# First version of a hand-synchronised relational GNN and GRU kernel: a software pipeline over 64 graphs with lagged gate, normalisation and store stages on five engines

A Trainium2 kernel in raw Bass, reviewed for correctness before it was run.

## The reference

~~~python
import numpy as np
import jax
import jax.numpy as jnp
def _softmax(x, axis=-1):
    return jax.nn.softmax(x, axis=axis)
def _gelu(x):
    return jax.nn.gelu(x, approximate=True)
def _silu(x):
    return jax.nn.silu(x)
def _sigmoid(x):
    return jax.nn.sigmoid(x)
def _layernorm(x, axis=-1, eps=1e-05):
    m = jnp.mean(x, axis=axis, keepdims=True)
    v = jnp.var(x, axis=axis, keepdims=True)
    return (x - m) / jnp.sqrt(v + eps)
def _scatter_add(tgt, idx, src, axis=0):
    return tgt.at[idx].add(src)
def _segment_sum(src, seg, n):
    return jax.ops.segment_sum(src, seg, n)
kernel_name = 'mk_adj_seq_d1_adj_r2_39fcec'
def setup_inputs(seed: int=0):
    np.random.seed(seed)
    _w = jnp.asarray
    def _rec_inputs():
        import jax
        import jax.numpy as jnp
        _gk = jax.random.key(seed)
        x = 0.0003765 + 1 * jax.random.normal(jax.random.fold_in(_gk, 1), (64, 128, 256), jnp.float32)
        _w = (1.0 + jnp.arange(128, dtype=jnp.float32)) ** (-0.5)
        _w = _w / _w.mean()
        _pij = jnp.clip(0.0625 * _w[:, None] * _w[None, :], 0.0, 1.0)
        _a = jax.random.uniform(jax.random.fold_in(_gk, 2), (64, 128, 128)) < _pij
        adj = _a.astype(jnp.int32)
        return (x, adj)
    x, adj = _rec_inputs()
    def _L0_gnn_setup():
        import jax, jax.numpy as jnp
        import numpy as np
        B, N, H, D = (8, 512, 256, 4)
        EPS = 1e-08
        LN_EPS = 1e-05
        def _linear(x, W, b):
            return x @ W.T + b
        key = jax.random.key(seed)
        ks = jax.random.split(key, 20)
        inp = {'adj': jax.random.randint(ks[0], (B, N, N), 0, D + 1, dtype=jnp.int32), 'relative_pos': jax.random.randint(ks[1], (B, N, N), 0, 16, dtype=jnp.int32), 'hid': jax.random.normal(ks[2], (B, N, H), dtype=jnp.float32), 'Wd': jax.random.normal(ks[3], (H, D * H), dtype=jnp.float32) * (1.0 / np.sqrt(D * H)), 'bd': jnp.zeros((H,), jnp.float32)}
        s = 1.0 / np.sqrt(H)
        for i, nm in enumerate(['ri', 'rh', 'zi', 'zh', 'ni', 'nh']):
            inp['W' + nm] = jax.random.normal(ks[4 + i], (H, H), dtype=jnp.float32) * s
            inp['b' + nm] = jnp.zeros((H,), jnp.float32)
        inp['gamma'] = jnp.ones((H,), jnp.float32)
        inp['beta'] = jnp.zeros((H,), jnp.float32)
        return inp
    _L0_gnn_all = _L0_gnn_setup()
    _L0_gnn_in = {k: v for k, v in _L0_gnn_all.items() if k in ('Wd', 'bd', 'Wri', 'bri', 'Wrh', 'brh', 'Wzi', 'bzi', 'Wzh', 'bzh', 'Wni', 'bni', 'Wnh', 'bnh', 'gamma', 'beta')}
    del _L0_gnn_all
    return {'x': x, 'adj': adj, 'L0_gnn_Wd': _L0_gnn_in['Wd'], 'L0_gnn_bd': _L0_gnn_in['bd'], 'L0_gnn_Wri': _L0_gnn_in['Wri'], 'L0_gnn_bri': _L0_gnn_in['bri'], 'L0_gnn_Wrh': _L0_gnn_in['Wrh'], 'L0_gnn_brh': _L0_gnn_in['brh'], 'L0_gnn_Wzi': _L0_gnn_in['Wzi'], 'L0_gnn_bzi': _L0_gnn_in['bzi'], 'L0_gnn_Wzh': _L0_gnn_in['Wzh'], 'L0_gnn_bzh': _L0_gnn_in['bzh'], 'L0_gnn_Wni': _L0_gnn_in['Wni'], 'L0_gnn_bni': _L0_gnn_in['bni'], 'L0_gnn_Wnh': _L0_gnn_in['Wnh'], 'L0_gnn_bnh': _L0_gnn_in['bnh'], 'L0_gnn_gamma': _L0_gnn_in['gamma'], 'L0_gnn_beta': _L0_gnn_in['beta']}
def reference(x, adj, L0_gnn_Wd, L0_gnn_bd, L0_gnn_Wri, L0_gnn_bri, L0_gnn_Wrh, L0_gnn_brh, L0_gnn_Wzi, L0_gnn_bzi, L0_gnn_Wzh, L0_gnn_bzh, L0_gnn_Wni, L0_gnn_bni, L0_gnn_Wnh, L0_gnn_bnh, L0_gnn_gamma, L0_gnn_beta):
    import jax
    import jax.numpy as jnp
    def _L0_gnn_ref(adj, relative_pos, hid, Wd, bd, Wri, bri, Wrh, brh, Wzi, bzi, Wzh, bzh, Wni, bni, Wnh, bnh, gamma, beta):
        import jax, jax.numpy as jnp
        import numpy as np
        B, N, H, D = (8, 512, 256, 4)
        EPS = 1e-08
        LN_EPS = 1e-05
        def _linear(x, W, b):
            return x @ W.T + b
        dt = hid.dtype
        labels = jnp.arange(1, D + 1, dtype=adj.dtype)
        mask = (adj[None] == labels[:, None, None, None]).astype(dt)
        weight = mask / (jnp.sum(mask, axis=-1, keepdims=True) + EPS)
        agg = jnp.einsum('dbmn,bnh->bmdh', weight, hid).reshape(hid.shape[0], hid.shape[1], D * H)
        out = jax.nn.relu(_linear(agg, Wd, bd))
        r = jax.nn.sigmoid(_linear(out, Wri, bri) + _linear(hid, Wrh, brh))
        z = jax.nn.sigmoid(_linear(out, Wzi, bzi) + _linear(hid, Wzh, bzh))
        n = jnp.tanh(_linear(out, Wni, bni) + r * _linear(hid, Wnh, bnh))
        out = (1.0 - z) * n + z * hid
        mu = jnp.mean(out, axis=-1, keepdims=True)
        var = jnp.var(out, axis=-1, keepdims=True)
        return (out - mu) / jnp.sqrt(var + LN_EPS) * gamma + beta
    x = _L0_gnn_ref(adj, adj, x, L0_gnn_Wd, L0_gnn_bd, L0_gnn_Wri, L0_gnn_bri, L0_gnn_Wrh, L0_gnn_brh, L0_gnn_Wzi, L0_gnn_bzi, L0_gnn_Wzh, L0_gnn_bzh, L0_gnn_Wni, L0_gnn_bni, L0_gnn_Wnh, L0_gnn_bnh, L0_gnn_gamma, L0_gnn_beta)
    return x
_drawn_inputs = setup_inputs
def setup_inputs(seed=0):
    import zlib
    import numpy as np
    out = dict(_drawn_inputs(seed))
    spreads = {'L0_gnn_bd': (0.0, 0.1),
     'L0_gnn_bri': (0.0, 0.66),
     'L0_gnn_brh': (0.0, 0.615),
     'L0_gnn_bzi': (0.0, 0.1),
     'L0_gnn_bzh': (0.0, 0.1),
     'L0_gnn_bni': (0.0, 0.1),
     'L0_gnn_bnh': (0.0, 0.1),
     'L0_gnn_gamma': (1.0, 0.2),
     'L0_gnn_beta': (0.0, 0.1)}
    factors = {'L0_gnn_Wri': 2.797}
    for name, (base, spread) in spreads.items():
        noise = np.random.default_rng([zlib.crc32(name.encode()), seed]).standard_normal(out[name].shape)
        drawn = base * np.exp(spread * noise) if base else spread * noise
        out[name] = jnp.asarray(drawn.astype(out[name].dtype))
    for name, factor in factors.items():
        out[name] = (out[name] * factor).astype(out[name].dtype)
    return out
~~~

## The kernel

A first version; none has passed the check yet.

The kernel computes the relational aggregation, the GRU update and the layer norm for 64 graphs, with explicit semaphores between the engines. Each step projects one graph. Gates run on groups of four graphs four steps later, layer norm follows at a lag of eight steps, and the store at nine. fp32 operands are split into high and low float32r parts so that the matmuls keep accuracy. The middle 48 steps are rolled into a loop of eight-step bodies whose wait values scale with the round, and vector work is interleaved so that its own waits are covered by other work.

~~~python
import concourse.bass as bass
from concourse import mybir
from contextlib import ExitStack
GRAPHS, N, H, D = 64, 128, 256, 4
EPS, LN_EPS = 1e-8, 1e-5
GROUP = 4
HC = H // 128
COLS = GROUP * N
LAG_GATES = GROUP
LAG_FINAL = 2 * GROUP
LAG_STORE = LAG_FINAL + 1
STEPS = GRAPHS + LAG_STORE
BODY = 2 * GROUP
FIRST = 3 * GROUP
ROUNDS = 6
LAST = FIRST + ROUNDS * BODY
def gnn_kernel(nc, x, adj, wdT, wgT, bd, b_r, b_z, b_n, gamma, beta, out):
    f32, f32r, bf16, i32 = mybir.dt.float32, mybir.dt.float32r, mybir.dt.bfloat16, mybir.dt.int32
    ALU, ACT = mybir.AluOpType, mybir.ActivationFunctionType
    x_groups = x.rearrange("(k g) n h -> k n g h", g=GROUP)
    adj_groups = adj.rearrange("(k g) m n -> k m g n", g=GROUP)
    ctx = ExitStack()
    with ctx:
        def sb(name, shape, dt=f32):
            return ctx.enter_context(nc.sbuf_tensor(name, shape, dt))
        def bank(name):
            return ctx.enter_context(nc.psum_tensor(name, [128, 512], f32))
        def sem(name):
            return ctx.enter_context(nc.semaphore(name))
        wd_f = sb("wd_f", [128, HC, D * H])
        wd_hi = sb("wd_hi", [128, HC, D * H], f32r)
        wd_lo = sb("wd_lo", [128, HC, D * H], f32r)
        wg_f = sb("wg_f", [128, HC, 6 * H])
        wg_hi = sb("wg_hi", [128, HC, 6 * H], f32r)
        wg_lo = sb("wg_lo", [128, HC, 6 * H], f32r)
        ident = sb("ident", [128, 128])
        ones_bf = sb("ones_bf", [128, 1], bf16)
        labels = sb("labels", [128, D, N])
        bd_rows = sb("bd_rows", [128, H])
        gamma_rows = sb("gamma_rows", [128, H])
        beta_rows = sb("beta_rows", [128, H])
        bias_in = sb("bias_in", [128, 6, HC])
        bias_r = sb("bias_r", [128, HC])
        bias_z = sb("bias_z", [128, HC])
        power = sb("power", [128, 1])
        x_in = sb("x_in", [128, 2, GROUP, H])
        adj_in = sb("adj_in", [128, 2, GROUP, N], i32)
        xT_f = sb("xT_f", [128, 2, HC, COLS])
        xT_hi = sb("xT_hi", [128, 2, HC, COLS], f32r)
        xT_lo = sb("xT_lo", [128, 2, HC, COLS], f32r)
        x_keep = sb("x_keep", [128, COLS])
        masks = sb("masks", [128, 2, D, N], f32r)
        y_hi = sb("y_hi", [128, D * H], f32r)
        y_lo = sb("y_lo", [128, D * H], f32r)
        counts = sb("counts", [128, D])
        rcount = sb("rcount", [128, D])
        out_rows = sb("out_rows", [128, H])
        oT_hi = sb("oT_hi", [128, 2, HC, COLS], f32r)
        oT_lo = sb("oT_lo", [128, 2, HC, COLS], f32r)
        r_sb = sb("r_sb", [128, COLS])
        z_sb = sb("z_sb", [128, COLS])
        rn_sb = sb("rn_sb", [128, COLS])
        pre_n = sb("pre_n", [128, COLS])
        n_sb = sb("n_sb", [128, COLS])
        h_minus_n = sb("h_minus_n", [128, COLS])
        z_part = sb("z_part", [128, COLS])
        mixT = sb("mixT", [128, 2, HC, COLS])
        stats = sb("stats", [128, 6])
        mean_var = sb("mean_var", [128, 2, 2])
        var_eps = sb("var_eps", [128, 1])
        rstd = sb("rstd", [128, 2])
        centred = sb("centred", [128, 2, H])
        normed = sb("normed", [128, GROUP, H])
        y_bank = [bank("y_bank0"), bank("y_bank1")]
        p_bank = [bank("p_bank0"), bank("p_bank1")]
        rz_bank = bank("rz_bank")
        n_bank = bank("n_bank")
        in_bank = bank("in_bank")
        io_bank = bank("io_bank")
        wd_loaded = sem("wd_loaded")
        wg_loaded = sem("wg_loaded")
        vec_loaded = sem("vec_loaded")
        ident_zero = sem("ident_zero")
        const_ready = sem("const_ready")
        wd_hi_ready = sem("wd_hi_ready")
        wd_ready = sem("wd_ready")
        wg_hi_ready = sem("wg_hi_ready")
        wg_ready = sem("wg_ready")
        bias_ready = sem("bias_ready")
        in_loaded = [sem("in_loaded0"), sem("in_loaded1")]
        stored = [sem(f"stored{g}") for g in range(GROUP)]
        inT_done = sem("inT_done")
        xhi_ready = sem("xhi_ready")
        xf_ready = sem("xf_ready")
        xlo_ready = sem("xlo_ready")
        masks_ready = sem("masks_ready")
        y0_done = sem("y0_done")
        y1_done = sem("y1_done")
        yhi0_ready = sem("yhi0_ready")
        yhi1_ready = sem("yhi1_ready")
        ylo0_ready = sem("ylo0_ready")
        ylo1_ready = sem("ylo1_ready")
        p_done = sem("p_done")
        label_sum = [sem(f"label_sum{d}") for d in range(D)]
        io_done = sem("io_done")
        ohi_ready = sem("ohi_ready")
        counts_ready = sem("counts_ready")
        rcount_ready = sem("rcount_ready")
        olo_ready = sem("olo_ready")
        hid_used = sem("hid_used")
        n_done = sem("n_done")
        rz_done = sem("rz_done")
        rz_read = sem("rz_read")
        n_read = sem("n_read")
        tanh_ready = sem("tanh_ready")
        keep_ready = sem("keep_ready")
        hn_ready = sem("hn_ready")
        zp_ready = sem("zp_ready")
        mix_ready = sem("mix_ready")
        rows_done = sem("rows_done")
        stats_ready = sem("stats_ready")
        mv_ready = sem("mv_ready")
        rows_read = sem("rows_read")
        ve_ready = sem("ve_ready")
        rstd_ready = sem("rstd_ready")
        norm_ready = sem("norm_ready")
        def run_steps(eng, step):
            for i in range(FIRST):
                step(i, lambda n, k=BODY: n)
            with eng.Fori(0, ROUNDS) as rnd:
                for i in range(FIRST, FIRST + BODY):
                    step(i, lambda n, k=BODY: rnd * k + n)
            for i in range(LAST, STEPS):
                step(i, lambda n, k=BODY: n)
        def has_graph(i):
            return 0 <= i < GRAPHS
        def part_of(i):
            p = i - LAG_GATES
            return p, (p % GROUP) // 2, p % 2 == 1
        def ring(graph):
            return (graph // GROUP) % 2
        def cols(graph):
            return slice((graph % GROUP) * N, (graph % GROUP + 1) * N)
        block = ctx.enter_context(nc.Block())
        @block.sync
        def _(sp):
            def load_group(k, index):
                sp.dma_start(x_in[:, k % 2, :, :], x_groups[index]).then_inc(in_loaded[k % 2], 16)
                sp.dma_start(adj_in[:, k % 2, :, :], adj_groups[index]).then_inc(in_loaded[k % 2], 16)
            load_group(0, 0)
            for c in range(HC):
                sp.dma_start(wd_f[:, c, :], wdT[:, c, :]).then_inc(wd_loaded, 16)
            for t, src in enumerate((bd, gamma, beta)):
                dst = (bd_rows, gamma_rows, beta_rows)[t]
                sp.dma_start(dst[:, :], src.partition_broadcast(128)).then_inc(vec_loaded, 16)
            for t, src in enumerate((b_r, b_z, b_n)):
                sp.dma_start(bias_in[:, 2 * t:2 * t + 2, :], src).then_inc(vec_loaded, 16)
            for c in range(HC):
                sp.dma_start(wg_f[:, c, :], wgT[:, c, :]).then_inc(wg_loaded, 16)
            def step(i, up):
                k = i // GROUP
                if i % GROUP == 0 and (k + 1) * GROUP < GRAPHS:
                    if k >= 1:
                        sp.wait_ge(inT_done, up(k * GROUP))
                    load_group(k + 1, up(k + 1, 2))
                j = i - LAG_STORE
                if has_graph(j):
                    sp.wait_ge(norm_ready, up(j + 1))
                    sp.dma_start(out[up(j)], normed[:, j % GROUP, :]).then_inc(stored[j % GROUP], 16)
            run_steps(sp, step)
            for g in range(GROUP):
                sp.wait_ge(stored[g], 16 * GRAPHS // GROUP)
        @block.tensor
        def _(pe):
            def transpose_inputs(i, up):
                if i % GROUP == 0:
                    pe.wait_ge(in_loaded[ring(i)], up(32 * (i // BODY + 1), 32))
                slot = ring(i)
                for c in range(HC):
                    nc.tensor.transpose(in_bank[:, c * 128:(c + 1) * 128],
                                        x_in[:, slot, i % GROUP, c * 128:(c + 1) * 128], ident[:, :])
                nc.tensor.transpose(in_bank[:, H:H + N], adj_in[:, slot, i % GROUP, :].bitcast(f32),
                                    ident[:, :]).then_inc(inT_done, 1)
            def project(i, up):
                for b in range(2):
                    if i >= 1:
                        pe.wait_ge((ylo0_ready, ylo1_ready)[b], up(i))
                    o = slice(b * 512, (b + 1) * 512)
                    terms = [(xT_hi, wd_hi), (xT_hi, wd_lo), (xT_lo, wd_hi)]
                    for c in range(HC):
                        for t, (xt, w) in enumerate(terms):
                            last = nc.tensor.matmul(y_bank[b][:, :], xt[:, ring(i), c, cols(i)], w[:, c, o],
                                                    start=(c == 0 and t == 0), stop=(c == HC - 1 and t == 2))
                    last.then_inc((y0_done, y1_done)[b], 1)
            def gate_terms(bank_, gate, o, w_in, hi, lo, slot, first, final):
                at = slice(gate * H + o * 128, gate * H + (o + 1) * 128)
                for c in range(HC):
                    for t, (w, m) in enumerate([(wg_hi, hi), (wg_hi, lo), (wg_lo, hi)]):
                        last = nc.tensor.matmul(bank_[:, :], w[:, c, at], m[:, slot, c, :],
                                                start=(first and c == 0 and t == 0),
                                                stop=(final and c == HC - 1 and t == 2))
                return last
            pe.wait_ge(const_ready, 1)
            transpose_inputs(0, lambda n, k=0: n)
            def step(i, up):
                if has_graph(i):
                    if i == 0:
                        pe.wait_ge(wd_ready, 1)
                    pe.wait_ge(xlo_ready, up(i + 1))
                    project(i, up)
                if i <= GRAPHS:
                    if i - LAG_STORE >= 0:
                        pe.wait_ge(rows_read, up(i - LAG_STORE + 1))
                    if has_graph(i):
                        pe.wait_ge(masks_ready, up(i + 1))
                        halves = masks[:, i % 2, :, :].bitcast(bf16).rearrange("n d (m t) -> n d m t", t=2)
                        for d in range(D):
                            last = nc.tensor.matmul(io_bank[:, H + d:H + d + 1], halves[:, d, :, 1],
                                                    ones_bf[:, :], start=True, stop=True)
                    if has_graph(i - 1):
                        pe.wait_ge(label_sum[D - 1], up(i))
                        for c in range(HC):
                            last = nc.tensor.transpose(io_bank[:, c * 128:(c + 1) * 128],
                                                       out_rows[:, c * 128:(c + 1) * 128], ident[:, :])
                    last.then_inc(io_done, 1)
                if has_graph(i + 1):
                    transpose_inputs(i + 1, up)
                p, o, is_zn = part_of(i)
                if has_graph(p):
                    slot = ring(p)
                    if p == 0:
                        pe.wait_ge(wg_ready, 1)
                    else:
                        pe.wait_ge(rz_read, up(p))
                    last = gate_terms(rz_bank, 4 if is_zn else 3, o, None, xT_hi, xT_lo, slot, True, False)
                    if is_zn:
                        last.then_inc(hid_used, 1)
                    if p:
                        pe.wait_ge(n_read, up(p))
                    if is_zn:
                        last = gate_terms(n_bank, 2, o, None, oT_hi, oT_lo, slot, True, True)
                        last.then_inc(n_done, 1)
                    else:
                        last = gate_terms(n_bank, 5, o, None, xT_hi, xT_lo, slot, True, True)
                        last.then_inc(n_done, 1)
                        last = None
                j = i - LAG_FINAL
                if has_graph(j):
                    if i <= GRAPHS:
                        pe.wait_ge(olo_ready, up(i))
                    else:
                        pe.wait_ge(rows_read, up(j))
                    if j % GROUP == 0:
                        pe.wait_ge(mix_ready, up(2 * (j // GROUP + 1), 4))
                    for c in range(HC):
                        last = nc.tensor.transpose(io_bank[:, c * 128:(c + 1) * 128],
                                                   mixT[:, ring(j), c, cols(j)], ident[:, :])
                    last.then_inc(rows_done, 1)
                if has_graph(p):
                    if p % GROUP == 0:
                        pe.wait_ge(olo_ready, up(p + GROUP))
                    gate_terms(rz_bank, 1 if is_zn else 0, o, None, oT_hi, oT_lo, slot, False, True)\
                        .then_inc(rz_done, 1)
                if has_graph(i):
                    pe.wait_ge(ylo1_ready, up(i + 1))
                    for d in range(D):
                        for y in (y_hi, y_lo):
                            last = nc.tensor.matmul(p_bank[d // 2][:, (d % 2) * H:(d % 2 + 1) * H],
                                                    masks[:, i % 2, d, :], y[:, d * H:(d + 1) * H],
                                                    start=(y is y_hi), stop=(y is y_lo))
                    last.then_inc(p_done, 1)
            run_steps(pe, step)
        @block.scalar
        def _(act):
            def split_inputs(i, up):
                act.wait_ge(inT_done, up(i + 1))
                src = in_bank[:, 0:H].rearrange("p (c n) -> p c n", c=HC)
                if i % GROUP == 0 and i >= BODY:
                    act.wait_ge(hid_used, up(2 * (i // GROUP - 1), 4))
                nc.scalar.activation(xT_hi[:, ring(i), :, cols(i)], src, ACT.Copy).then_inc(xhi_ready, 1)
                if i % GROUP == 0 and i >= BODY:
                    act.wait_ge(hn_ready, up(2 * (i // GROUP - 2) + 1, 4))
                    act.wait_ge(keep_ready, up(i // GROUP - 1, 2))
                nc.scalar.activation(xT_f[:, ring(i), :, cols(i)], src, ACT.Copy).then_inc(xf_ready, 1)
            act.wait_ge(wd_loaded, 16 * HC)
            nc.scalar.activation(wd_hi[:, :, :], wd_f[:, :, :], ACT.Copy).then_inc(wd_hi_ready, 1)
            split_inputs(0, lambda n, k=0: n)
            def step(i, up):
                p, o, is_zn = part_of(i - 1)
                if has_graph(p):
                    if p == 0:
                        act.wait_ge(bias_ready, 2)
                    act.wait_ge(rz_done, up(p + 1))
                    if p >= 2:
                        if is_zn:
                            act.wait_ge(mix_ready, up((p - 1) // 2, 4))
                        else:
                            act.wait_ge(n_read, up(p - 1))
                    dst, b = (z_sb, bias_z) if is_zn else (r_sb, bias_r)
                    nc.scalar.activation(dst[:, :], rz_bank[:, :], ACT.Sigmoid, bias=b[:, o:o + 1])\
                        .then_inc(rz_read, 1)
                    if is_zn:
                        act.wait_ge(n_read, up(p + 1))
                        nc.scalar.activation(n_sb[:, :], pre_n[:, :], ACT.Tanh, bias=bias_in[:, 4, o:o + 1])\
                            .then_inc(tanh_ready, 1)
                if has_graph(i):
                    for b in range(2):
                        act.wait_ge((y0_done, y1_done)[b], up(i + 1))
                        nc.scalar.activation(y_hi[:, b * 512:(b + 1) * 512], y_bank[b][:, :], ACT.Copy)\
                            .then_inc((yhi0_ready, yhi1_ready)[b], 1)
                if has_graph(i - 1):
                    act.wait_ge(io_done, up(i + 1))
                    src = io_bank[:, 0:H].rearrange("p (c n) -> p c n", c=HC)
                    nc.scalar.activation(oT_hi[:, ring(i - 1), :, cols(i - 1)], src, ACT.Relu)\
                        .then_inc(ohi_ready, 1)
                if i == 0:
                    act.wait_ge(wg_loaded, 16 * HC)
                    for c in range(HC):
                        nc.scalar.activation(wg_hi[:, c, :], wg_f[:, c, :], ACT.Copy).then_inc(wg_hi_ready, 1)
                if has_graph(i + 1):
                    split_inputs(i + 1, up)
                p, o, is_zn = part_of(i)
                if has_graph(p) and p % GROUP == 2:
                    if p >= GROUP:
                        act.wait_ge(hn_ready, up(2 * (p // GROUP), 4))
                    nc.scalar.activation(x_keep[:, :], xT_f[:, ring(p), 1, :], ACT.Copy)\
                        .then_inc(keep_ready, 1)
            run_steps(act, step)
        @block.vector
        def _(dve):
            def split_inputs(i, up):
                dve.wait_ge(xf_ready, up(i + 1))
                nc.vector.tensor_tensor(xT_lo[:, ring(i), :, cols(i)], xT_f[:, ring(i), :, cols(i)],
                                        xT_hi[:, ring(i), :, cols(i)].bitcast(f32), ALU.subtract)\
                    .then_inc(xlo_ready, 1)
                if i >= 2:
                    dve.wait_ge(p_done, up(i - 1))
                adjT = in_bank[:, H:H + N].bitcast(i32).unsqueeze(1).broadcast_to([128, D, N])
                nc.vector.tensor_tensor(masks[:, i % 2, :, :], adjT, labels[:, :, :], ALU.is_equal)\
                    .then_inc(masks_ready, 1)
            for d in range(D):
                last = nc.vector.memset(labels[:, d, :], float(d + 1))
            last.then_inc(bias_ready, 1)
            dve.wait_ge(bias_ready, 1)
            split_inputs(0, lambda n, k=0: n)
            dve.wait_ge(wd_hi_ready, 1)
            nc.vector.tensor_tensor(wd_lo[:, :, :], wd_f[:, :, :], wd_hi[:, :, :].bitcast(f32), ALU.subtract)\
                .then_inc(wd_ready, 1)
            dve.wait_ge(vec_loaded, 16 * 6)
            nc.vector.tensor_tensor(bias_r[:, :], bias_in[:, 0, :], bias_in[:, 1, :], ALU.add)
            nc.vector.tensor_tensor(bias_z[:, :], bias_in[:, 2, :], bias_in[:, 3, :], ALU.add)\
                .then_inc(bias_ready, 1)
            def step(i, up):
                p, o, is_zn = part_of(i - 1)
                if has_graph(p):
                    if not is_zn:
                        dve.wait_ge(rz_read, up(p + 1))
                        nc.vector.scalar_tensor_tensor(rn_sb[:, :], n_bank[:, :], bias_in[:, 5, o:o + 1],
                                                       r_sb[:, :], ALU.add, ALU.mult).then_inc(n_read, 1)
                    else:
                        dve.wait_ge(n_done, up(p + 1))
                        dve.wait_ge(n_read, up(p))
                        if p >= 2:
                            dve.wait_ge(tanh_ready, up((p - 1) // 2, 4))
                        nc.vector.tensor_tensor(pre_n[:, :], n_bank[:, :], rn_sb[:, :], ALU.add)\
                            .then_inc(n_read, 1)
                if has_graph(i - 1):
                    dve.wait_ge(p_done, up(i))
                    for d in range(D):
                        dve.wait_ge(label_sum[d - 1] if d else rcount_ready, up(i))
                        nc.vector.scalar_tensor_tensor(
                            out_rows[:, :], p_bank[d // 2][:, (d % 2) * H:(d % 2 + 1) * H], rcount[:, d:d + 1],
                            out_rows[:, :] if d else bd_rows[:, :], ALU.mult, ALU.add).then_inc(label_sum[d], 1)
                j = i - LAG_STORE
                if has_graph(j):
                    dve.wait_ge(rstd_ready, up(j + 1))
                    dve.wait_ge(rows_read, up(j + 1))
                    if j >= GROUP:
                        dve.wait_ge(stored[j % GROUP], up(16 * (j // GROUP), 32))
                    nc.vector.scalar_tensor_tensor(normed[:, j % GROUP, :], centred[:, j % 2, :],
                                                   rstd[:, j % 2:j % 2 + 1], beta_rows[:, :],
                                                   ALU.mult, ALU.add).then_inc(norm_ready, 1)
                if has_graph(i):
                    for b in range(2):
                        dve.wait_ge((yhi0_ready, yhi1_ready)[b], up(i + 1))
                        at = slice(b * 512, (b + 1) * 512)
                        nc.vector.tensor_tensor(y_lo[:, at], y_bank[b][:, :], y_hi[:, at].bitcast(f32),
                                                ALU.subtract).then_inc((ylo0_ready, ylo1_ready)[b], 1)
                if i <= GRAPHS:
                    if i == 0:
                        dve.wait_ge(io_done, 1)
                    else:
                        dve.wait_ge(ohi_ready, up(i))
                if has_graph(i):
                    nc.vector.tensor_scalar(counts[:, :], io_bank[:, H:H + D], EPS, None, ALU.add)\
                        .then_inc(counts_ready, 1)
                if has_graph(i - 1):
                    src = io_bank[:, 0:H].rearrange("p (c n) -> p c n", c=HC)
                    nc.vector.scalar_tensor_tensor(oT_lo[:, ring(i - 1), :, cols(i - 1)], src, 0.0,
                                                   oT_hi[:, ring(i - 1), :, cols(i - 1)].bitcast(f32),
                                                   ALU.max, ALU.subtract).then_inc(olo_ready, 1)
                if has_graph(i):
                    dve.wait_ge(counts_ready, up(i + 1))
                    nc.vector.reciprocal(rcount[:, :], counts[:, :]).then_inc(rcount_ready, 1)
                if i == 0:
                    for c in range(HC):
                        dve.wait_ge(wg_hi_ready, c + 1)
                        last = nc.vector.tensor_tensor(wg_lo[:, c, :], wg_f[:, c, :], wg_hi[:, c, :].bitcast(f32),
                                                       ALU.subtract)
                    last.then_inc(wg_ready, 1)
                if has_graph(i + 1):
                    split_inputs(i + 1, up)
                if has_graph(p) and is_zn:
                    dve.wait_ge(hn_ready, up((p + 1) // 2, 4))
                    dve.wait_ge(rz_read, up(p + 1))
                    nc.vector.tensor_tensor(z_part[:, :], z_sb[:, :], h_minus_n[:, :], ALU.mult)\
                        .then_inc(zp_ready, 1)
                j = i - LAG_FINAL
                if has_graph(j):
                    dve.wait_ge(rows_done, up(j + 1))
                    nc.vector.bn_stats(stats[:, :], io_bank[:, 0:H]).then_inc(stats_ready, 1)
                if has_graph(p) and is_zn:
                    dve.wait_ge(zp_ready, up((p + 1) // 2, 4))
                    nc.vector.tensor_tensor(mixT[:, ring(p), o, :], z_part[:, :], n_sb[:, :], ALU.add)\
                        .then_inc(mix_ready, 1)
                if has_graph(j):
                    dve.wait_ge(stats_ready, up(j + 1))
                    nc.vector.bn_aggr(mean_var[:, j % 2, :], stats[:, :]).then_inc(mv_ready, 1)
                    dve.wait_ge(mv_ready, up(j + 1))
                    nc.vector.scalar_tensor_tensor(centred[:, j % 2, :], io_bank[:, 0:H],
                                                   mean_var[:, j % 2, 0:1], gamma_rows[:, :],
                                                   ALU.subtract, ALU.mult).then_inc(rows_read, 1)
            run_steps(dve, step)
        @block.gpsimd
        def _(pool):
            nc.gpsimd.memset(ones_bf[:, :], 1.0)
            nc.gpsimd.memset(power[:, :], -0.5).then_inc(ident_zero, 1)
            nc.gpsimd.memset(ident[:, :], 0.0).then_inc(ident_zero, 1)
            pool.wait_ge(ident_zero, 2)
            nc.gpsimd.affine_select(out=ident[:, :], in_=ident[:, :], compare_op=ALU.not_equal, fill=1.0,
                                    base=0, pattern=[[-1, 128]], channel_multiplier=1).then_inc(const_ready, 1)
            def step(i, up):
                p, o, is_zn = part_of(i - 1)
                if has_graph(p) and is_zn:
                    half = (p + 1) // 2
                    pool.wait_ge(tanh_ready, up(half, 4))
                    if half > 1:
                        pool.wait_ge(zp_ready, up(half - 1, 4))
                    if o:
                        pool.wait_ge(keep_ready, up(p // GROUP + 1, 2))
                    h = x_keep[:, :] if o else xT_f[:, ring(p), 0, :]
                    nc.gpsimd.tensor_tensor(h_minus_n[:, :], h, n_sb[:, :], ALU.subtract).then_inc(hn_ready, 1)
                j = i - LAG_FINAL
                if has_graph(j):
                    pool.wait_ge(mv_ready, up(j + 1))
                    nc.gpsimd.tensor_scalar(var_eps[:, :], mean_var[:, j % 2, 1:2], LN_EPS, None, ALU.add)\
                        .then_inc(ve_ready, 1)
                    pool.wait_ge(ve_ready, up(j + 1))
                    nc.gpsimd.tensor_tensor(rstd[:, j % 2:j % 2 + 1], var_eps[:, :], power[:, :], ALU.pow)\
                        .then_inc(rstd_ready, 1)
            run_steps(pool, step)
def kernel(x, adj, L0_gnn_Wd, L0_gnn_bd, L0_gnn_Wri, L0_gnn_bri, L0_gnn_Wrh, L0_gnn_brh, L0_gnn_Wzi, L0_gnn_bzi,
           L0_gnn_Wzh, L0_gnn_bzh, L0_gnn_Wni, L0_gnn_bni, L0_gnn_Wnh, L0_gnn_bnh, L0_gnn_gamma, L0_gnn_beta):
    import numpy as np
    import concourse.bacc as bacc
    from concourse.bass_utils import run_bass_kernel_spmd
    def chunked(w):
        w = np.asarray(w)
        return w.T.reshape(HC, 128, w.shape[0]).transpose(1, 0, 2)
    def column(b):
        return np.asarray(b).reshape(HC, 128).T
    def pair(a, b):
        return np.ascontiguousarray(np.stack([column(a), column(b)], axis=1))
    wd = np.asarray(L0_gnn_Wd).reshape(H, D, H)
    wdT = np.concatenate([chunked(wd[:, d, :]) for d in range(D)], axis=2)
    wgT = np.concatenate([chunked(w) for w in (L0_gnn_Wri, L0_gnn_Wzi, L0_gnn_Wni,
                                               L0_gnn_Wrh, L0_gnn_Wzh, L0_gnn_Wnh)], axis=2)
    arrays = {
        "x": np.ascontiguousarray(x), "adj": np.ascontiguousarray(adj),
        "wdT": np.ascontiguousarray(wdT), "wgT": np.ascontiguousarray(wgT),
        "bd": np.ascontiguousarray(L0_gnn_bd),
        "b_r": pair(L0_gnn_bri, L0_gnn_brh), "b_z": pair(L0_gnn_bzi, L0_gnn_bzh),
        "b_n": pair(L0_gnn_bni, L0_gnn_bnh),
        "gamma": np.ascontiguousarray(L0_gnn_gamma), "beta": np.ascontiguousarray(L0_gnn_beta),
    }
    nc = bacc.Bacc("TRN2", target_bir_lowering=False, num_devices=1)
    args = [nc.dram_tensor(f"in_{n}", a.shape, mybir.dt.from_np(a.dtype), kind="ExternalInput").ap()
            for n, a in arrays.items()]
    args.append(nc.dram_tensor("out", (GRAPHS, N, H), mybir.dt.float32, kind="ExternalOutput").ap())
    gnn_kernel(nc, *args)
    res = run_bass_kernel_spmd(nc, [{f"in_{n}": a for n, a in arrays.items()}], core_ids=[0])
    return res.results[0]["out"]
~~~

## The check

The check is the build for the chip, then a run in the instruction-level simulator with its race detector on. The run must end, and the outputs must be finite and agree with the reference within bounds. The ways it can end:

A. it passes
B. a data race: two accesses to the same memory (SBUF, PSUM or DRAM) that nothing orders, a PSUM bank conflict among them
C. a semaphore race: a wait that different increments can meet, or an increment or clear that is not ordered with a wait and can change what the wait sees
D. deadlock or hang: instructions wait on each other for ever, whether the build finds the cycle, the simulator stops, or the run times out
E. NaN or inf turns up in an output or on the way
F. wrong values: finite, but they differ from the reference by more than the check allows
G. a read of memory that was never written or still holds another tile's data, or an access out of bounds
H. the build refuses the kernel: no space, an operand or instruction that the hardware rules do not allow, or a check of the builder such as low-precision accumulation
I. the chip stops the program with an error

## The review, before the run

**Least trusted place: the order of `rows_done` and `mix_ready` in the vector step.**

The vector engine handles part `p = i - 5`, because it calls `part_of(i - 1)`. It handles final graph `j = i - 8`. `mix_ready` has one producer, the `mixT` add, which runs only for odd `p`. It reaches 1 at step 6 (p=1), and its second increment belongs to step 8 (p=3).

Step 8 on each engine:
- PE, j=0: `pe.wait_ge(mix_ready, up(2 * (j // GROUP + 1), 4))` asks for 2. Only after that come the `mixT` transposes and `last.then_inc(rows_done, 1)`.
- DVE, p=3 and j=0: after `z_part` it executes `dve.wait_ge(rows_done, up(j + 1))`, which asks for 1. The `mixT` add for p=3 stands below that wait and the `bn_stats`.

PE needs the second mix before it raises `rows_done`, and DVE needs `rows_done` before it issues the second mix. Nothing else increments either semaphore. Each engine runs its own instruction stream in order, so this is a cycle. ACT then stops on `rz_done` 5, Pool on `mv_ready` and SP on `norm_ready`.

The dependency itself is real: graph 0 needs `mixT` chunk c=1, which p=3 writes. Weakening the PE wait would therefore read missing data. The add has to move above the `rows_done` wait.

**Can step 8 be reached?** Yes.
- Step 7: ACT's `split_inputs(8)` needs `hid_used` 2. PE gives it at p=3 after `rz_read` 3 and `n_read` 3, and both come from the top of step 7.
- Step 8: `tanh_ready` 2, `hn_ready` 2 and `zp_ready` 2 all arrive before the blocked wait.

**A second fault, later.** The store guard `if j >= GROUP` is evaluated while tracing. The loop body starts at i=12, so j=3 and the wait on `stored[3]` is left out of every round. In round 1 graph 11 overwrites `normed[:, 3, :]` with nothing ordering it after graph 7's store. The latest store wait is `stored[2]` for graph 6. This would be a data race at global step 20, after the stall.

**Checked and sound**
- `in_bank`: `xlo_ready` and `masks_ready` cover both ACT copies and the mask read before the next transposes.
- `y_bank`, `y_hi`, `y_lo`: PE waits `ylo0_ready`/`ylo1_ready`, and DVE's read follows ACT's through `yhi*_ready`.
- `p_bank`: `label_sum[D - 1]` comes before the next writes. The two groups in each bank run one after the other, so a start flag clears no open sum.
- `rz_bank`: the hidden half starts and the second half accumulates, with no other start in that bank between them.
- `n_bank`: guarded by `n_read`. For even parts, `rz_read` follows the PE matmuls transitively.
- - `io_bank`: `rows_read`, `io_done`, `ohi_ready` and `olo_ready`, and in the first steps `masks_ready`, serialise PE, ACT and DVE.
- Input DMA: the next load into a slot waits `inT_done`. The last index is 5·2+5=15, in bounds. The `in_loaded` waits use the full total of 32 per group, in line with the Trainium skill's DMA page, which says that only the full count means the data landed.
- - Capacity: eight PSUM banks, about 160 KiB of SBUF per partition and fewer semaphores than the 256 on the core, of which some are reserved.
- Operands: no vector instruction has two PSUM tensor inputs, and Pool touches only SBUF.
- Layout: the gate order (ri, zi, ni, rh, zh, nh) matches indices 0 to 5. Odd bf16 halves of fp32 1.0 are 1.0, so the counts are right.
- Numerics: empty labels give 0·1e8=0. The three-term high/low split keeps precision.

Remaining doubt is whether the build refuses a float32r operand or the Pool `ALU.pow`.

Chances: A 1%, B 4%, C 1%, D 87%, E 1%, F 1%, G 1%, H 4%, I 0%.

Forecast: D

## The result

The version deadlocked.

~~~text
DeadlockException: Deadlock detected!
simulate(): machine quiescent with 46 timeline(s) still parked — deadlock:
  core 0 I-1804: parked on SemWait { wait: SyncWait { sync_type: semaphore, id: 139, ant_name: Some("rz_done"), wait_mode: sem_ge_imm, wait_value: Some(5), wait_reg: None }, receive_overhead_ns: 4 }
  core 0 I-2321: parked on SemWait { wait: SyncWait { sync_type: semaphore, id: 147, ant_name: Some("rows_done"), wait_mode: sem_ge_imm, wait_value: Some(1), wait_reg: None }, receive_overhead_ns: 7 }
  core 0 I-2323: parked on DeviceAcquire { device: Engine { engine: DVE, component: WAIT_STAGE }, role: OTHER, parts: DeviceParts { mask: 65535, mode: 0 } }
  core 0 I-2325: parked on DeviceAcquire { device: Engine { engine: DVE, component: WAIT_STAGE }, role: OTHER, parts: DeviceParts { mask: 65535, mode: 0 } }
  core 0 I-2327: parked on DeviceAcquire { device: Engine { engine: DVE, component: WAIT_STAGE }, role: OTHER, parts: DeviceParts { mask: 65535, mode: 0 } }
  core 0 I-2329: parked on DeviceAcquire { device: Engine { engine: DVE, component: WAIT_STAGE }, role: OTHER, parts: DeviceParts { mask: 65535, mode: 0 } }
  core 0 I-2331: parked on DeviceAcquire { device: Engine { engine: DVE, component: WAIT_STAGE }, role: OTHER, parts: DeviceParts { mask: 65535, mode: 0 } }
  core 0 I-3084: parked on SemWait { wait: SyncWait { sync_type: semaphore, id: 149, ant_name: Some("mv_ready"), wait_mode: sem_ge_imm, wait_value: Some(1), wait_reg: None }, receive_overhead_ns: 35 }
  core 0 I-3086: parked on DeviceAcquire { device: Engine { engine: Pool, component: WAIT_STAGE }, role: OTHER, parts: DeviceParts { mask: 65535, mode: 0 } }
  core 0 I-3088: parked on DeviceAcquire { device: Engine { engine: Pool, component: WAIT_STAGE }, role: OTHER, parts: DeviceParts { mask: 65535, mode: 0 } }
  core 0 I-3090: parked on DeviceAcquire { device: Engine { engine: Pool, component: WAIT_STAGE }, role: OTHER, parts: DeviceParts { mask: 65535, mode: 0 } }
  core 0 I-3092: parked on DeviceAcquire { device: Engine { engine: Pool, component: WAIT_STAGE }, role: OTHER, parts: DeviceParts { mask: 65535, mode: 0 } }
  core 0 I-622: parked on DeviceAcquire { device: Engine { engine: PE, component: WAIT_STAGE }, role: OTHER, parts: DeviceParts { mask: 65535, mode: 0 } }
  core 0 I-622: parked on SemWait { wait: SyncWait { sync_type: semaphore, id: 146, ant_name: Some("mix_ready"), wait_mode: sem_ge_imm, wait_value: Some(2), wait_reg: None }, receive_overhead_ns: 29 }
[cut]
~~~

## The repair

A later version passed the same check. Against the failing version:

~~~diff
--- before.py
+++ after.py
@@ -7,12 +7,12 @@
 HC = H // 128
 COLS = GROUP * N
 LAG_GATES = GROUP
-LAG_FINAL = 2 * GROUP
+LAG_FINAL = 2 * GROUP + 1
 LAG_STORE = LAG_FINAL + 1
 STEPS = GRAPHS + LAG_STORE
 BODY = 2 * GROUP
-FIRST = 3 * GROUP
-ROUNDS = 6
+FIRST = 4 * GROUP
+ROUNDS = 5
 LAST = FIRST + ROUNDS * BODY
 def gnn_kernel(nc, x, adj, wdT, wgT, bd, b_r, b_z, b_n, gamma, beta, out):
     f32, f32r, bf16, i32 = mybir.dt.float32, mybir.dt.float32r, mybir.dt.bfloat16, mybir.dt.int32
@@ -43,6 +43,7 @@
         bias_r = sb("bias_r", [128, HC])
         bias_z = sb("bias_z", [128, HC])
         power = sb("power", [128, 1])
+        ln_eps = sb("ln_eps", [128, 1])
         x_in = sb("x_in", [128, 2, GROUP, H])
         adj_in = sb("adj_in", [128, 2, GROUP, N], i32)
         xT_f = sb("xT_f", [128, 2, HC, COLS])
@@ -424,6 +425,7 @@
                     nc.vector.tensor_tensor(mixT[:, ring(p), o, :], z_part[:, :], n_sb[:, :], ALU.add)\
                         .then_inc(mix_ready, 1)
                 if has_graph(j):
+                    dve.wait_ge(vec_loaded, 16 * 6)
                     dve.wait_ge(stats_ready, up(j + 1))
                     nc.vector.bn_aggr(mean_var[:, j % 2, :], stats[:, :]).then_inc(mv_ready, 1)
                     dve.wait_ge(mv_ready, up(j + 1))
@@ -434,6 +436,7 @@
         @block.gpsimd
         def _(pool):
             nc.gpsimd.memset(ones_bf[:, :], 1.0)
+            nc.gpsimd.memset(ln_eps[:, :], LN_EPS)
             nc.gpsimd.memset(power[:, :], -0.5).then_inc(ident_zero, 1)
             nc.gpsimd.memset(ident[:, :], 0.0).then_inc(ident_zero, 1)
             pool.wait_ge(ident_zero, 2)
@@ -453,7 +456,7 @@
                 j = i - LAG_FINAL
                 if has_graph(j):
                     pool.wait_ge(mv_ready, up(j + 1))
-                    nc.gpsimd.tensor_scalar(var_eps[:, :], mean_var[:, j % 2, 1:2], LN_EPS, None, ALU.add)\
+                    nc.gpsimd.tensor_tensor(var_eps[:, :], mean_var[:, j % 2, 1:2], ln_eps[:, :], ALU.add)\
                         .then_inc(ve_ready, 1)
                     pool.wait_ge(ve_ready, up(j + 1))
                     nc.gpsimd.tensor_tensor(rstd[:, j % 2:j % 2 + 1], var_eps[:, :], power[:, :], ALU.pow)\
~~~

## Which parts matter

Each of these was run through the same check:

- the repair without its part at lines 427 to 427 (from `dve.wait_ge(stats_ready, up(j + 1))`) of the failing version: passed the check
- the repair without its part at lines 456 to 456 (from `nc.gpsimd.tensor_scalar(var_eps[:, :], mean_var[:, j % 2, 1:2], LN_EPS`) of the failing version: passed the check
- only the part of the repair at lines 10 to 10 (from `LAG_FINAL = 2 * GROUP`) of the failing version: failed with a data race ("RaceCondition: Single-core race (core 0) / WRITE(normed) without proper synchronization with prior op READ(normed) that updates stored2 to 32, but this WRITE only waited on stored2 >= 16. The prior op is SDMA packets on HWDGE queue of SP (qSPDynamicHW) engines 0,1,2,3,4,5,6,7,8,9,10,11,12,13,14,15 (#28 on engine 0). / Prior Instruction I-156 :  SP DMACopy out=[dt.float32@out_set:R[SP_tmp_154][[256, 128], [1, 256]], R64[SP_bcreg1_lo:SP_bcreg1_hi]] in=[dt.float32@normed_set+512:[[1024, 128], [1, 256]], R64[SP_bcreg1_lo:SP_bcreg1_hi]] queue=qSPDynamicHW mod")
- the repair without its part at lines 14 to 15 (from `FIRST = 3 * GROUP`) of the failing version: failed with a data race ("RaceCondition: Single-core race (core 0) / WRITE(normed) without proper synchronization with prior op READ(normed) that updates stored2 to 32, but this WRITE only waited on stored2 >= 16. The prior op is SDMA packets on HWDGE queue of SP (qSPDynamicHW) engines 0,1,2,3,4,5,6,7,8,9,10,11,12,13,14,15 (#28 on engine 0). / Prior Instruction I-156 :  SP DMACopy out=[dt.float32@out_set:R[SP_tmp_154][[256, 128], [1, 256]], R64[SP_bcreg1_lo:SP_bcreg1_hi]] in=[dt.float32@normed_set+512:[[1024, 128], [1, 256]], R64[SP_bcreg1_lo:SP_bcreg1_hi]] queue=qSPDynamicHW mod")
- the repair without its part at lines 437 to 437 (from `nc.gpsimd.memset(power[:, :], -0.5).then_inc(ident_zero, 1)`) of the failing version: read memory that it had not written, or went out of bounds ("RuntimeError: Attempt to read data for sbuf tensor ln_eps (id: 22) accessed memory that's uninitialized")
- only the part of the repair at lines 14 to 15 (from `FIRST = 3 * GROUP`) of the failing version: deadlocked, as before

## Why

The fault is a cycle between the tensor engine's wait on `mix_ready` and the vector engine's wait on `rows_done`, both in step 8.

**The counts.** The vector step takes part `p = i - 5`, through `part_of(i - 1)`, and final graph `j = i - 8`. Only the `mixT` add raises `mix_ready`, once per odd part. It reaches 1 at step 6 (p=1), and its second increment belongs to step 8 (p=3). Step 8 is also the first with j=0.

**Code order in step 8.**
- PE: `pe.wait_ge(mix_ready, up(2 * (j // GROUP + 1), 4))` asks for 2. Below it stand the `mixT` transposes and `last.then_inc(rows_done, 1)`.
- DVE: `dve.wait_ge(rows_done, up(j + 1))` asks for 1. Below it stand `bn_stats` and the `mixT` add that would make `mix_ready` 2.

PE holds the increment DVE needs, and DVE holds the increment PE needs. Each holder is stopped at a wait that precedes its increment.

The report shows both: `rows_done` with `wait_value: Some(1)` and `mix_ready` with `wait_value: Some(2)`. The other printed entries follow from it. ACT is parked on `rz_done` 5, which PE raises for p=4 further down step 8. Pool is parked on `mv_ready` 1, which DVE raises after `bn_aggr`. The collision is structural: group k would meet it at step 4k+8.

**The cure.** `LAG_FINAL = 2 * GROUP + 1` moves the final stage one step later. The `mixT` add for p=4k+3 stays at step 4k+8, while PE asks for that mix at step 4k+9. At step 8 DVE has j=-1 and no `rows_done` wait, so the add runs. Neither wait of the cycle is weakened, so this is a cure. That part alone turned the deadlock into a data race, and `FIRST`/`ROUNDS` alone deadlocked as before.

**The second fault.** The guard `if j >= GROUP` is evaluated in Python while the body is written out once. With the lag repaired and `FIRST` still 12, LAG_STORE is 10, so the body starts at j=2. The steps for j=2 and j=3 carry no `stored` wait in any round. In round 1 the first body step is graph 10, which writes `normed` slot 2. Graph 6's store from that slot raises `stored2` to 32. DVE's last wait there was for graph 6 itself, at 16. The tool's values and the offset `normed_set+512` (2·256) agree with this.

`FIRST = 4 * GROUP` starts the body at j=6, so every body step emits its wait. `ROUNDS = 5` keeps the loop whole: 16 + 5·8 = 56, with the tail up to step 73. This too is a cure. The repair without it gave the same race message.

**Unrelated lines.** The added `vec_loaded` wait could be dropped, and the vector preamble already waits for 96. The Pool `tensor_scalar` could stay. The `ln_eps` memset is needed only because the new `tensor_tensor` reads `ln_eps`.

**Not settled.** The `LAG_FINAL` and `FIRST`/`ROUNDS` parts together with nothing else: not run. Moving the `mixT` add above the `rows_done` wait would also break the cycle by code order: not run. It would leave the store race, at slot 3 in the old numbering.

## On a chip

The deadlock would hang a chip too: the code makes two in-order engines wait for each other, and the Trainium skill's page "Debugging Trainium Hangs" lists an unsatisfiable set of semaphore waits as a cause of hangs. The missing `stored` wait could let a row tile be overwritten while its store is still reading it; whether the timing on a chip would do so is not run.

## The review in hindsight

The review was right in letter and cause. The deciding step was to list `part_of(i - 1)` and `i - LAG_FINAL` side by side for step 8. It then read the two engines in code order: "PE needs the second mix before it raises `rows_done`, and DVE needs `rows_done` before it issues the second mix." It also checked that step 8 is reachable, and it named the followers ACT (`rz_done` 5) and Pool (`mv_ready`), which the report confirms. The SP follower is not in the part of the report printed.

It also found the trace-time guard `if j >= GROUP`. It predicted slot 3 and graph 11 at global step 20 for the old lag. With the lag moved by one, the runs showed the same fault at slot 2, and the counts give graph 10, again at step 20.

There are two small flaws. "The add has to move above the `rows_done` wait" gives one remedy as the only one. The repair left the order alone and moved the final stage a step later. The reachability note also places `hid_used` 2 after `n_read` 3, but PE raises `hid_used` above that wait; the conclusion is unchanged. The doubt over float32r operands and the Pool `ALU.pow` came to nothing, since the passing version keeps both.

## What to carry to other kernels

In a lagged pipeline, write out for one step which item each stage handles on each engine. Where an engine waits for a stage's result before it produces that result's own prerequisite, move the work, the lag, or the wait, keeping each wait ahead of the access it guards, and then recheck buffer reuse and loop guards.

When a rolled loop body is traced once, evaluate every Python guard at each step of the body as it is traced. A guard that is false at a step drops that step's wait from all rounds, and here the race surfaced only once the deadlock was gone.
